# A change to a kernel

A Trainium2 kernel in raw Bass. Each change is traced through the code before it is run; then its result is given, and at the end why.

## The inputs

The reference program's inputs, by name, type and shape:

~~~text
x: float32 [6250, 128]
src: int32 [106250]
dst: int32 [106250]
edge_weight: float32 [106250]
L0_gnn_W1l: float32 [128, 128]
L0_gnn_b1l: float32 [128]
L0_gnn_W1r: float32 [128, 128]
L0_gnn_W2l: float32 [128, 128]
L0_gnn_b2l: float32 [128]
L0_gnn_W2r: float32 [128, 128]
L1_gnn_W_conv: float32 [128, 64]
L1_gnn_b_conv: float32 [64]
L1_gnn_W_lin: float32 [64, 128]
L1_gnn_b_lin: float32 [128]
L2_gnn_W1: float32 [128, 128]
L2_gnn_b1: float32 [128]
L2_gnn_W2: float32 [128, 128]
L2_gnn_b2: float32 [128]
L3_gnn_batch_ptr: int32 [11]
L3_gnn_W: float32 [3, 4, 128, 128]
L3_gnn_bias: float32 [3, 128]
L3_gnn_gamma: float32 [3, 128]
L3_gnn_beta: float32 [3, 128]
~~~

## The kernel

This version passes the check below. Parts that the changes do not touch are left out, as marked.

~~~python
import concourse.bass as bass
from concourse import mybir
from contextlib import ExitStack
import itertools
F32 = mybir.dt.float32
I32 = mybir.dt.int32
BF16 = mybir.dt.bfloat16
ALU = mybir.AluOpType
ACT = mybir.ActivationFunctionType
P = 128
N, D, E = 6250, 128, 106250
D1 = 64
TILES = -(-N // P)
LAST = N - (TILES - 1) * P
CHUNKS = 832
STEPS = CHUNKS + TILES - 1
# ... lines 17 to 21 left out
RING = 64
# ... lines 23 to 25 left out
GT = 7
# ... lines 27 to 29 left out
HOPS = 3
LAYERS = 3
LINKS = 16
STAGES = 5
assert RING >= AHEAD + 32 and RING >= NQ + TILES - 1 and STEPS % BODY == 0
assert CHUNKS % RING == 0 and TILES % GT == 0
CHP = 36
STP = CHP
MIX = 16
BIAS = 16
QS = 8
RB = 3
HOTS = 27
HB = 3
WIN = 64
LOWS = [min(max((15 * c - 56) >> 1, 0), 2 * P - WIN) for c in range(CHP)]
LEAD, TRAIL = 6, 8
GAP = 4
FAR = 8
QUOTA = [0, 161, 80, 150, 141]
SLOTS = 6
UNIT = 4
ZQ = 2
NEAR = 40
WIDE = 680
WALK = 15
# ... lines 56 to 59 left out
class Split:
    def __init__(self, sparse, dense, lead=LEAD, trail=TRAIL, gap=GAP, last=GAP):
        self.sparse, self.dense, self.lead, self.trail = sparse, dense, lead, trail
        self.ns = sum(sparse)
        assert self.ns + sum(dense) == TILES and not any(w % 2 for w in sparse)
        self.starts = [sum(dense[:k]) for k in range(len(dense) + 1)]
        self.pairs = self.ns // 2
        self.batches = self.pairs * STP // HB
        self.mm = sum(dense) * TILES
        self.beats = self.mm // 11
        order = [(-(-sum(dense[:k + 1]) * TILES * self.beats // self.mm) - 1, 0, self.ns + self.starts[k], w, k)
                 for k, w in enumerate(dense)]
        order += [(self.beat_of(sum(sparse[:q + 1]) // 2 * STP // HB - 1), 1, sum(sparse[:q]), w, q)
                  for q, w in enumerate(sparse)]
        self.order = sorted(order)
        self.ng = len(order)
        self.rank = {(o[1], o[4]): r for r, o in enumerate(self.order)}
        self.turns = [self.order[0][0] + 1]
        for o in self.order[1:-1]:
            self.turns.append(max(o[0] + 1, self.turns[-1] + gap))
        self.turns.append(max(self.order[-1][0] + 1, self.turns[-1] + last))
        self.zeros = 7 * (len(dense) - 1) + -(-TILES // (28 if dense[-1] == 1 else 7))
        self.zeros_short = 4 * len(dense)
# ... lines 83 to 98 left out
EARLY = Split([4, 4], [4] * 9 + [3, 2], 12, 8)
LATE = Split([4, 4, 4, 4, 2], [4] * 7 + [3], 9, -2, last=2)
SECOND = Split([4, 4], [4] * 9 + [3, 2], 12, 8, FAR, FAR)
SPLITS = [FIRST, SECOND] + [EARLY] * 3 + [LATE] * 9
CUTS = [0, 3, 7, len(EARLY.dense)]
# ... lines 104 to 120 stand in the diff
PAIR0 = [sum(p.pairs for p in SPLITS[:a]) for a in range(STG + 1)]
BEAT0 = [sum(p.beats for p in SPLITS[:a]) for a in range(STG + 1)]
UNIT0 = [sum(len(SPLITS[i].dense) * FROM[i].ng for i in range(a)) for a in range(STG + 1)]
DENSE = [(a, k) for a in range(STG) for k in range(len(SPLITS[a].dense))]
SPARSE = [(a, q) for a in range(STG) for q in range(len(SPLITS[a].sparse))]
DENSE_AT = {g: i for i, g in enumerate(DENSE)}
SPARSE_AT = {g: i for i, g in enumerate(SPARSE)}
MOST = max(p.pairs for p in SPLITS)
NS = TILES - 1
# ... lines 130 to 134 left out
BOUNDS = [(max(0, 17 * P * n - 1500) // (P * P), min((17 * P * n + 1500) // (P * P), CG - 1)) for n in range(1, TILES)]
SPAN = CHP - WALK
WB = SPAN // HB
# ... lines 138 to 151 left out
    return sum(SPLITS[i].ng for i in (1, 2, 4, 7, 10) if i < a) + (r * 2 if a == STG - 1 else r)
def xo_turn(a, r):
    return sum(SPLITS[i].ng for i in (0, 1, 2, 3, 4, 7, 10) if i < a) + r
# ... lines 155 to 157 left out
    return sum(SPLITS[i].ng for i in range(a) if turns_back(KINDS[i])) + r
ROWS = ["L0_gnn_b1l", "L0_gnn_b2l", "L1_gnn_b_lin", "L2_gnn_b1", "L2_gnn_b2"]
SQUARE = ["L0_gnn_W1l", "L0_gnn_W1r", "L0_gnn_W2l", "L0_gnn_W2r"]
def program(nc, A, out):
    ctx = ExitStack()
    with ctx:
# ... lines 164 to 167 left out
        def sem(name):
            return ctx.enter_context(nc.semaphore(name))
# ... lines 170 to 176 left out
        counts = nc.dram_tensor("counts", (len(EARLY.dense) * P, TILES * 512), BF16, kind="Internal").ap()
        weights = nc.dram_tensor("weights", (len(LATE.dense) * P, TILES * 512), F32, kind="Internal").ap()
# ... lines 179 to 183 left out
        deg_sums = sb("deg_sums", [P, TILES + 1, 2])
        degs = deg_sums[:, 1:TILES + 1, :]
        rcnt = sb("rcnt", [P, TILES])
        dinv = sb("dinv", [P, 2, TILES])
# ... lines 188 to 201 left out
        same = sb("same", [P, NC])
        lane_idx = [sb(f"lane_idx{i}", [P, p.lane], I32) for i, p in enumerate(LISTS)]
        lane_val = [sb(f"lane_val{i}", [P, p.lane], F32 if i == NC else BF16) for i, p in enumerate(LISTS)]
        f_src = sb("f_src", [P, MOST * CHP], I32)
        f_wgt = sb("f_wgt", [P, MOST * CHP])
        f_dst = sb("f_dst", [P, TILES, SPAN])
# ... lines 208 to 213 left out
        f_dst_flat = f_dst[:, :, :].rearrange("p t c -> p (t c)")
# ... lines 215 to 223 left out
        d2sq = sb("d2sq", [P, TILES])
# ... lines 225 to 236 left out
        hot = sb("hot", [P, SPAN, P])
# ... lines 238 to 257 left out
        w3 = sb("w3", [P, LAYERS * (HOPS + 1), D])
# ... lines 259 to 265 left out
        iota = sb("iota", [P, P])
# ... lines 267 to 274 left out
        oflat = acc[:, :, :].rearrange("p t d -> p (t d)")
# ... lines 276 to 288 left out
        after = [3584 + 7 * sum(p.width for p in LISTS[:i]) for i in range(NC + 1)]
        lanes = [[rflat[:, at + i * p.width:at + (i + 1) * p.width] for i in range(7)] for p, at in zip(LISTS[:NC], after)]
        assert after[NC] <= SLOTS * UNIT * 512 and 7 * LISTS[NC].width <= CHP * D
        lanes.append([tabs[:, i * LISTS[NC].width:(i + 1) * LISTS[NC].width] for i in range(7)])
        below = hot[:, 0:12, :].rearrange("p h d -> p (h d)")
        rows_at = RBLOCKS * P
        rows_d = tabs[:, 0:rows_at].rearrange("p (k e) -> p k e", e=P)
        rows_w = tabs[:, rows_at:2 * rows_at].rearrange("p (k e) -> p k e", e=P)
# ... lines 297 to 305 stand in the diff
        t_bank = [pwide[:, 1024 + i * 512:1536 + i * 512] for i in range(2)]
        o_bank = [pwide[:, 2048 + i * 512:2560 + i * 512] for i in range(2)]
        def names(text):
            return [sem(n) for n in text.split()]
        (in_edges, in_x, in_w, g_const, v_nat, pad_out, p_walk, v_walk, walk_dma, v_steps, p_tabs, v_tabs,
         v_chain, a_deg) = names(
            "in_edges in_x in_w g_const v_nat pad_out p_walk v_walk walk_dma v_steps p_tabs v_tabs v_chain a_deg")
        landed = [sem(f"landed{q}") for q in range(NQ)]
        idx_staged, pe_step, hot_ready, acc_done = names("idx_staged pe_step hot_ready acc_done")
# ... lines 315 to 318 left out
        v_group = sem("v_group")
        window_rows, v_unfit, p_unfit, g_lows = names("window_rows v_unfit p_unfit g_lows")
        lanes_in, p_flag, v_flag, lanes_ready, x_copied, kept = names(
            "lanes_in p_flag v_flag lanes_ready x_copied kept")
        zeroed_counts, zeroed_weights = ([sem(f"zeroed_{m}{i}") for i in range(ZQ)] for m in ("counts", "weights"))
        back = sem("back")
        norm_rdy, norm_ps, norm_turned, narrow_ps = names("norm_rdy norm_ps norm_turned narrow_ps")
        acc_final = sem("acc_final")
        v_same, e_out, lanes_free, w_nat = names("v_same e_out lanes_free w_nat")
        scattered = [sem(f"scattered{q}") for q in range(QS)]
        v_begun, off_ready, fast_rows, p_fast, v_x, in_h, fast_go, parts_rdy = names(
            "v_begun off_ready fast_rows p_fast v_x in_h fast_go parts_rdy")
        chunk_in = [sem(f"chunk_in{c}") for c in range(CHP)]
        unit_in = [sem(f"unit_in{i}") for i in range(SLOTS)]
        (unit_used, hot_built, batch_done, x_rdy, rows_out, z_done, f_zt_ps, f_zt_done, f_h_ps, f_h_done,
         lin_done, po_done, f_var, f_sd, xo_rdy, fin_rdy, f_chain, f_kept, f_back, f_out) = names(
# ... lines 335 to 342 left out
        class Way:
            steps = STEPS
# ... lines 345 to 360 left out
        def zero(eng, split, matrix_, zeroed, deep):
            for i in range(split.zeros):
# ... lines 363 to 365 left out
                of = matrix_[min(g, len(split.dense) - 1) * P:(min(g, len(split.dense) - 1) + 1) * P, :]
                if split.dense[-1] > 1 or g < len(split.dense) - 1:
                    eng.dma_start(of[:, h * 3584:(h + 1) * 3584], zflat).then_inc(zeroed[i % deep], 16)
# ... lines 369 to 405 left out
        def _(sp):
            d, s, w = A["dst"], A["src"], A["edge_weight"]
            k6 = 6 * P
            def natural(nat, a):
                sp.dma_start(nat[:, 0:6, :], a[0:k6 * P].rearrange("(k p e) -> p k e", p=P, e=P)).then_inc(in_edges, 16)
                sp.dma_start(nat[0:FULL - k6, 6, :], a[k6 * P:FULL * P].rearrange("(p e) -> p e", e=P)).then_inc(in_edges, 16)
                sp.dma_start(nat[FULL - k6:FULL - k6 + 1, 6, 0:REST],
# ... lines 413 to 434 stand in the diff
            for i, at in enumerate([p.edge0 for p in LISTS] + [p.edge0 + p.lane * P for p in LISTS[:NC - 1]]):
                sp.dma_start(first_dst[:, i:i + 1], d[at:at + 1].rearrange("(p e) -> p e", p=1)).then_inc(lanes_in, 16)
            for to, a, tail in ((e_dst, d, pad_i), (e_src, s, zflat.bitcast(I32)), (e_wgt, w, zflat)):
                sp.dma_start(to[0:E].rearrange("(p e) -> p e", p=50), a.rearrange("(p e) -> p e", p=50)).then_inc(e_out, 16)
                sp.dma_start(to[E:EDGES].rearrange("(p e) -> p e", p=P), tail[:, 0:66]).then_inc(e_out, 16)
            sp.dma_start(xres[:, 0:TILES - 1, :],
                         A["x"][0:(TILES - 1) * P, :].rearrange("(t p) d -> p t d", p=P)).then_inc(in_x, 16)
            sp.dma_start(xres[0:LAST, TILES - 1, :], A["x"][(TILES - 1) * P:N, :]).then_inc(in_x, 16)
            def load_h():
                sp.dma_start(hcur[:, 0:TILES - 1, :],
                             A["x"][0:(TILES - 1) * P, :].rearrange("(t p) d -> p t d", p=P)).then_inc(in_h, 16)
                sp.dma_start(hcur[0:LAST, TILES - 1, :], A["x"][(TILES - 1) * P:N, :]).then_inc(in_h, 16)
            def fast():
                sp.wait_ge(lanes_free, 1)
                lane_load(lanes[NC][1].bitcast(I32), d, LISTS[NC])
                lane_load(lanes[NC][4].bitcast(I32), s, LISTS[NC])
                lane_load(lanes[NC][6], A["edge_weight"], LISTS[NC])
# ... lines 452 to 467 stand in the diff
                            first, nb = FROM[a].order[u][2], FROM[a].order[u][3]
                            if a == STAGES and n < UNIT0[a] + SLOTS:
# ... lines 470 to 475 left out
                            to = (room_short if a < STAGES else room)[:, n % SLOTS, 0:nb * w * P].rearrange("p (b n) -> p b n", b=nb)
                            sp.dma_start(to, of[:, first:first + nb, 0:w * P]).then_inc(unit_in[n % SLOTS], 16)
                sp.wait_ge(f_out, (LATE.ng + (LATE.dense[-1] > 1)) * 16)
            def whole(way):
# ... lines 480 to 490 left out
                sp.wait_ge(in_x, 32)
                sp.dma_start(table_v, xres[:, :, :]).then_inc(x_copied, 16)
                def dense(way, a, kind, layer):
                    rows_in = {0: hcur, 1: acc, 2: acc, 3: acc, "hop1": ring, "hop2": ring}.get(kind)
                    with sp.Fori(0, GROUPS) as g:
# ... lines 496 to 498 left out
                        sp.dma_start(table_v[:, bass.ds(g * GT, GT), :], from_).then_inc(table_done, 16)
# ... lines 500 to 513 left out
                for g in range(GROUPS):
                    sp.wait_ge(tb_ready, total * GROUPS + g + 1)
                    lo, hi = g * GT, min((g + 1) * GT, TILES - 1)
                    sp.dma_start(out_v[:, lo:hi, :], acc[:, lo:hi, :]).then_inc(out_done, 16)
                sp.dma_start(out[(TILES - 1) * P:N, :], acc[0:LAST, TILES - 1, :]).then_inc(out_done, 16)
# ... lines 519 to 521 left out
        def _(pool):
            pool.iota(iota_i[:, :], pattern=[[1, P]], base=0, channel_multiplier=0).then_inc(g_const, 1)
            pool.iota(ci[:, :], pattern=[[P, CG]], base=0, channel_multiplier=1).then_inc(g_const, 1)
            pool.iota(step_i, pattern=[[1, STEPS]], base=0, channel_multiplier=0).then_inc(g_const, 1)
            pool.memset(ones[:, :], 1.0).then_inc(g_const, 1)
            pool.memset(ident[:, :], 0.0).then_inc(g_const, 1)
            pool.wait_ge(g_const, 5)
            pool.affine_select(out=ident[:, :], in_=ident[:, :], compare_op=ALU.not_equal, fill=1.0, base=0,
                               pattern=[[-1, P]], channel_multiplier=1).then_inc(g_const, 1)
# ... lines 531 to 548 stand in the diff
                scatter(0, i)
            pool.wait_ge(off_ready, 1)
            pool.wait_ge(e_out, 96)
            blocks = [(k, rows_d.bitcast(I32), e_dst) for k in range(RBLOCKS)]
            blocks += [(k, rows_w, e_wgt) for k in range(RBLOCKS)] + [(k, rows_s.bitcast(I32), e_src) for k in range(WBLOCKS)]
            for k, rows_, pad in blocks:
                n = min(RB * CHP, (PAIRS - 1 - k * RB) * CHP + MIX + 3)
                runs = pad.rearrange("(e a) -> e a", a=1)
                pool.indirect_dma_start(out=rows_[0:n, k, :], out_offset=None, in_=runs[:, :],
                                        in_offset=bass.IndirectOffsetOnAxis(ap=off_i[0:n, k:k + 1], axis=0)
                                        ).then_inc(window_rows if pad is e_dst and k < WBLOCKS else fast_rows, 16)
            def fast():
                for i in range(AHEAD_OF_ROWS, LISTS[0].lane):
                    scatter(0, i)
                for which in range(1, NC):
                    pool.wait_ge(lanes_ready, which + 1)
                    wait_zeroed(pool, zeroed_counts, ZQ, 4 * CUTS[which + 1])
# ... lines 566 to 569 left out
                for a, p in enumerate(SPLITS):
# ... lines 571 to 573 left out
                    if a == 1:
                        wait_zeroed(pool, zeroed_weights, 1, LATE.zeros)
                    put = 0
                    for c in range(p.pairs * CHP):
                        pair, slot = divmod(c, CHP)
                        if PAIR0[a] + pair > 0:
                            freed = (PAIR0[a] + pair - 1) * STP + slot
                            pool.wait_ge(batch_done, freed // HB + 1)
                        if a and c % 2 == 0 and pace(a, c) > 0:
                            pool.wait_ge(unit_used, UNIT0[a] + pace(a, c))
                        pool.indirect_dma_start(out=ring_f[:, slot, :], out_offset=None, in_=rows_from[:, :],
                                                in_offset=bass.IndirectOffsetOnAxis(ap=f_src[:, c:c + 1], axis=0)
                                                ).then_inc(chunk_in[slot], 16)
                        while 0 < a < STAGES and put * p.pairs * CHP < (c + 1) * (QUOTA[a] - WINDOW):
                            scatter(NC, sum(QUOTA[:a]) + put)
                            put += 1
                    while 0 < a < STAGES and put < QUOTA[a]:
# ... lines 591 to 598 stand in the diff
                    for rows_, pad in ((dstep, dst_pad), (wstep, wgt_pad)):
                        pool.indirect_dma_start(out=rows_[:, k, :], out_offset=None, in_=pad[:, :],
                                                in_offset=bass.IndirectOffsetOnAxis(ap=chunk_idx[:, k:k + 1], axis=0)
                                                ).then_inc(walk_dma, 16)
                stages(pool, way, gather)
            def gather(way, a, kind, layer):
# ... lines 605 to 610 left out
                def lap(it, n):
                    for s in range(0, n, SUB):
                        pool.wait_ge(pe_step, way.step(a) + it * RING + (s + SUB - NQ))
                        if s % NQ == 0:
                            pool.wait_ge(idx_staged, a * (way.chunks // NQ) + it * (RING // NQ) + (s // NQ + 1))
                        pool.sem_inc(pool_go, 1)
                        for c in range(s, s + SUB):
                            pool.indirect_dma_start(out=ring[:, c, :], out_offset=None, in_=table[:, :],
                                                    in_offset=bass.IndirectOffsetOnAxis(ap=stage[:, c:c + 1], axis=0)
                                                    ).then_inc(landed[c % NQ], 16)
                laps, rest = divmod(way.chunks, RING)
# ... lines 622 to 813 left out
        def _(pe):
            pe.wait_ge(g_const, 6)
            pe.wait_ge(v_begun, 1)
            pe.matmul(pstep[1][:, 2:3 + NS], ones[:, :], begun[:, :], start=True, stop=True).then_inc(p_flag, 1)
            pe.wait_ge(v_unfit, 1)
            pe.wait_ge(v_same, NC)
# ... lines 820 to 824 left out
            for i in range(4):
                last = pe.transpose(pstep[0][:, i * P:(i + 1) * P], wraw[:, i, :], ident[:, :])
            last.then_inc(p_tabs, 1)
            slots = [pe.alloc_register(f"pe_slot{j}") for j in range(BODY)]
            def tables_and_degrees():
                pe.wait_ge(fast_rows, 2 * RBLOCKS * 16)
                pe.wait_ge(v_walk, 1)
                for k in range(RBLOCKS):
                    n = min(RB * CHP, (PAIRS - 1 - k * RB) * CHP + MIX + 3)
                    at = k // 4 * 512 + k % 4 * RB * CHP
                    pe.transpose(pwide[:, at:at + n], rows_df[0:n, k, :], ident[0:n, 0:n])
                    last = pe.transpose(pwide[:, 1536 + at:1536 + at + n], rows_w[0:n, k, :], ident[0:n, 0:n])
                    if k * RB < MOST:
# ... lines 838 to 855 stand in the diff
                    for k in range(CG):
                        pe.matmul(pT[:, half * 512:half * 512 + STEPS // 2], ones[:, :],
                                  ge[:, k, half * (STEPS // 2):(half + 1) * (STEPS // 2)], start=(k == 0), stop=(k == CG - 1))
                for s in range(CG):
                    n = min(P, STEPS - s * P)
                    for k in range(CG):
                        last = pe.matmul(pT[0:n, 1024 + s:1025 + s], ge[:, k, s * P:s * P + n], ones[:, 0:1],
                                         start=(k == 0), stop=(k == CG - 1))
                last.then_inc(p_tabs, 1)
                pe.wait_ge(w_nat, 2)
                for k in range(CG):
                    last = pe.transpose(pO[:, k * P:(k + 1) * P], snat[:, k, :], ident[:, :])
                last.then_inc(p_tabs, 1)
                pe.wait_ge(v_walk, 2)
                for k in range(CG):
                    last = pe.transpose(pT[:, k * P:(k + 1) * P], dstep[:, k, :], ident[:, :])
                last.then_inc(p_tabs, 1)
                for k in range(CG):
                    last = pe.transpose(pT[:, 1024 + k * P:1024 + (k + 1) * P], wstep[:, k, :], ident[:, :])
                last.then_inc(p_tabs, 1)
                pe.sem_inc(pe_step, STEP0)
                pe.wait_ge(v_tabs, 1)
                with pe.Fori(0, STEPS // BODY) as it:
                    for j in range(BODY):
                        if j % BATCH == 0:
                            pe.wait_ge(hot_ready, it * (BODY // BATCH) + (j // BATCH + 1))
                            pe.sem_inc(pe_go, 1)
                            pe.wait_ge(acc_done, it * BODY + (ACC0 + j - (BATCH - 1)))
# ... lines 884 to 886 left out
                        pe.matmul(o[:, 1:2], hot[:, j, :], wgt[:, bass.ds(it * BODY + j, 1)], start=True, stop=True
                                  ).then_inc(pe_step, 1)
            def step(way, a, it, j, gathers):
                if j % BATCH == 0:
                    pe.wait_ge(hot_ready, way.built(a) + it * (BODY // BATCH) + (j // BATCH + 1))
                    pe.wait_ge(acc_done, way.added(a) + it * BODY + (j - (BATCH - 1)))
                if gathers:
                    pe.wait_ge(landed[j % NQ], (a * (way.chunks // NQ) + it + j // NQ + 1) * 16)
                pe.sem_inc(pe_go, 1)
                slot = pe.snap(slots[j], min_val=0, max_val=RING - 1)
                pe.matmul(pstep[j // BATCH % 2][:, j % BATCH * D:(j % BATCH + 1) * D], hot[:, j, :],
                          ring[:, bass.ds(slot, 1), :], start=True, stop=True).then_inc(pe_step, 1)
            def load_slots(it):
                for q in range(0, BODY, 4):
                    pe.load(slots[q:q + 4], slot_row[0:1, bass.ds(it * (BODY) + q, 4)])
            def walk(way, a, gathers, lo, hi):
                with pe.Fori(lo, hi) as it:
                    load_slots(it)
                    for j in range(BODY):
# ... lines 906 to 912 stand in the diff
                        if a == STAGES and b == 0:
                            posts(BEAT0[a])
# ... lines 915 to 1071 left out
            def dense(way, a, kind, layer):
# ... lines 1073 to 1075 left out
                with pe.Fori(0, GROUPS) as g:
# ... lines 1077 to 1091 left out
                    for j in range(GT):
# ... lines 1093 to 1101 left out
                        else:
# ... lines 1103 to 1105 left out
                            last = pe.matmul(o, z, w3[:, bass.ds(layer * (HOPS + 1) + k, 1), :],
                                             start=(k != 1), stop=True)
                    last.then_inc(o_ps, 1)
# ... lines 1109 to 1113 left out
        def _(dve):
            V = nc.vector
            count = [0]
            def link(ins):
                count[0] += 1
                ins.then_inc(v_chain, 1)
                dve.wait_ge(v_chain, count[0])
# ... lines 1121 to 1135 left out
            link(V.tensor_single_scalar(spare_i[:, 2:3], spare_i[:, 0:1], 7, ALU.bitwise_and))
            link(V.tensor_copy(spare[:, :], spare_i[:, 1:3]))
            link(V.tensor_scalar(spare[:, 0:1], spare[:, 0:1], float(N), None, ALU.add))
# ... lines 1139 to 1184 stand in the diff
                apart = float(CUTS[which] * 512) if which < NC else 0.0
                link(V.tensor_scalar(l_f1, l_f1, spare[:, 1:2], apart, ALU.add, ALU.add))
                link(V.tensor_scalar(l_dst, l_dst, float(-(LATE if which == NC else EARLY).ns * P), None, ALU.add))
                if which == NC - 1:
                    link(V.tensor_scalar(l_dst2, l_dst, float(EARLY.starts[-2] * P), float(P), ALU.is_ge, ALU.mult))
# ... lines 1190 to 1205 left out
                link(V.tensor_scalar(l_f1, l_f1, float(TILES), None, ALU.mult))
                link(V.tensor_tensor(l_f0, l_f0, l_f1, ALU.add))
                link(V.tensor_tensor(l_f0, l_f0, l_dst2, ALU.add))
                link(V.tensor_copy(l_si, l_f0))
                link(V.tensor_single_scalar(l_hi, l_si, 9, ALU.logical_shift_left))
# ... lines 1211 to 1217 stand in the diff
            V.memset(from_[:, 0:1], 0.0)
            for lo in range(CG):
                at = [n for n, w in enumerate(BOUNDS) if w[0] == lo]
                if at:
                    V.memset(from_[:, at[0] + 1:at[-1] + 2], float(lo * P * P))
            for (lo, hi) in sorted(set(BOUNDS)):
                at = [n for n, w in enumerate(BOUNDS) if w == (lo, hi)]
# ... lines 1225 to 1227 left out
            for n0 in range(0, NS, 6):
                some = range(n0, min(n0 + 6, NS))
                for i, n in enumerate(some):
                    lo, hi = BOUNDS[n]
# ... lines 1232 to 1234 left out
                for i, n in enumerate(some):
                    ins = V.reduce_sum(begun[:, n + 1:n + 2], below[:, i * 2 * P:i * 2 * P + (BOUNDS[n][1] - BOUNDS[n][0] + 1) * P],
                                       axis=mybir.AxisListType.X)
                link(ins)
            dve.sem_inc(v_begun, 1)
            dve.wait_ge(lanes_in, 16 * LOADS)
# ... lines 1241 to 1248 left out
            lo, mid, hi = begun[0:1, 0:2 * full:2], begun[0:1, 1:2 * full:2], begun[0:1, 2:2 * full + 1:2]
# ... lines 1250 to 1325 left out
            def tables():
                dve.wait_ge(fast_rows, 2 * RBLOCKS * 16)
                last = MIX + 3
                dve.wait_ge(g_lows, CHP)
                V.tensor_copy(rows_df[0:RB * CHP, 0:RBLOCKS - 1, :], rows_d[0:RB * CHP, 0:RBLOCKS - 1, :].bitcast(I32))
                V.tensor_copy(rows_df[0:last, RBLOCKS - 1, :], rows_d[0:last, RBLOCKS - 1, :].bitcast(I32))
                V.tensor_copy(rows_sf[0:RB * CHP, :, :], rows_s[0:RB * CHP, :, :].bitcast(I32)).then_inc(v_walk, 1)
# ... lines 1333 to 1339 stand in the diff
                for t in range(TILES):
                    p, side = divmod(t, 2)
# ... lines 1342 to 1367 stand in the diff
                V.memset(wnat, 0.0).then_inc(w_nat, 1)
                V.memset(chunk_idx[:, :], 0)
                dve.sem_inc(post_done, 1)
                dve.sem_inc(tb_free, 1)
                dve.sem_inc(acc_done, ACC0)
# ... lines 1373 to 1381 left out
                for k in range(CG):
                    last = V.tensor_scalar(ge[:, k, :], step_f, cf[:, k:k + 1], None, ALU.is_ge)
                last.then_inc(p_walk, 1)
# ... lines 1385 to 1428 left out
            def walk(stepped, added, lo, hi, weighted, to_all, width):
                with dve.Fori(lo, hi) as it:
                    for q in range(0, BODY, 4):
                        dve.load(tiles[q % 8:q % 8 + 4], tile_row[0:1, bass.ds(it * BODY + q, 4)])
                        for j in range(q, q + BATCH):
# ... lines 1434 to 1437 left out
                            if j == q:
                                dve.wait_ge(pe_step, stepped + it * BODY + (j + BATCH))
                            dve.wait_ge(acc_done, added + it * BODY + (j + 1))
                            dve.sem_inc(dve_go, 1)
                            to = to_all[:, bass.ds(tile, 1), :]
                            c = j % BATCH * width
                            V.tensor_tensor(to, to, pstep[j // BATCH % 2][:, c:c + width].rearrange("p (a d) -> p a d", a=1),
                                            ALU.add).then_inc(acc_done, 1)
                dve.wait_ge(acc_done, added + (hi * BODY + 1))
                dve.sem_inc(dve_go, 1)
            def degrees():
                link(V.tensor_scalar(rcnt[:, :], degs[:, :, 0], 1.0, None, ALU.max))
                link(V.reciprocal(rcnt[:, :], rcnt[:, :]))
                link(V.tensor_scalar(degs[:, :, 0], degs[:, :, 0], 1.0, None, ALU.add))
                d2 = degs[:, :, :].rearrange("p t c -> p c t")
                link(V.tensor_scalar(dmask[:, :, :], d2, 0.0, None, ALU.is_gt))
                link(V.tensor_scalar(dinv[:, :, :], dmask[:, :, :], -1.0, 1.0, ALU.mult, ALU.add))
                link(V.tensor_tensor(dtmp[:, :, :], d2, dmask[:, :, :], ALU.mult))
                link(V.tensor_tensor(dtmp[:, :, :], dtmp[:, :, :], dinv[:, :, :], ALU.add))
                dve.sem_inc(v_steps, 2)
                dve.wait_ge(a_deg, 1)
                link(V.reciprocal(dinv[:, :, :], dtmp[:, :, :]))
                link(V.tensor_tensor(dinv[:, :, :], dinv[:, :, :], dmask[:, :, :], ALU.mult))
            def wide(col):
# ... lines 1462 to 1469 left out
            def split_up(to, x):
                rest = rest_of[:, 0:x.shape[1], 0:x.shape[2]]
                then(V.tensor_copy(to(0), x))
                then(V.tensor_tensor(rest, x, to(0), ALU.subtract))
                then(V.tensor_copy(to(1), rest))
# ... lines 1475 to 1480 stand in the diff
                    then(ins)
                dve.sem_inc(parts_rdy, 1)
# ... lines 1483 to 1496 stand in the diff
                        if n >= HOTS // HB:
                            dve.wait_ge(batch_done, n - HOTS // HB + 1)
                        for i in range(HB):
                            ins = one_hot(a, batch * HB + i)
# ... lines 1501 to 1509 left out
            def one_hot(a, s):
                pair, c = divmod(s, CHP)
                to, at = windows[:, (BATCH0[a] * HB + s) % HOTS, :], f_win[:, pair, c:c + 1]
# ... lines 1513 to 1516 left out
            def post(a, r):
# ... lines 1518 to 1528 left out
                if 1 <= G <= GROUP0[STAGES - 1] + 1:
                    dve.wait_ge(rows_out, min(G, GROUP0[STAGES - 1]) * 16)
                dve.wait_ge(lin_done, G + 1)
                rest = t_bank[1][:, 0:w * P].rearrange("p (t d) -> p t d", d=D)
# ... lines 1533 to 1794 left out
~~~

## The check

Each version is built for the chip and then run in the instruction-level simulator with its race detector on. The run must end, and the outputs must be finite and agree with the reference within bounds. A version can fail by a data race, a semaphore race, a deadlock, NaN or inf, wrong values, a read of memory that it has not written, or a refusal by the build. The simulator fills memory that was never written with NaN and refuses most reads of bytes that still belong to an earlier tile.

## Change 1, to the kernel above

~~~diff
--- before.py
+++ after.py
@@ -104,17 +104,18 @@
 NC = len(CUTS) - 1
 AHEAD_OF_ROWS = 90
 class Lanes:
-    def __init__(self, chunk0, chunk1, laps, lo, hi):
-        self.edge0, self.lane, self.laps, self.lo, self.hi = chunk0 * P, chunk1 - chunk0, laps, lo, hi
-        self.lap = self.lane // laps
-        self.width = self.lane + max(self.lap, NEAR + 1)
-        assert self.lane % laps == 0 and NEAR < self.lap
-LISTS = [Lanes(chunk0, chunk1, 5, (EARLY.ns + 4 * CUTS[i]) * P, min((EARLY.ns + 4 * CUTS[i + 1]) * P, N))
+    def __init__(self, chunk0, chunk1, lo, hi):
+        self.edge0, self.lane, self.lo, self.hi = chunk0 * P, chunk1 - chunk0, lo, hi
+        self.width = NEAR + self.lane + NEAR + 1
+        assert NEAR < self.lane <= self.edge0
+LISTS = [Lanes(chunk0, chunk1, (EARLY.ns + 4 * CUTS[i]) * P, min((EARLY.ns + 4 * CUTS[i + 1]) * P, N))
          for i, (chunk0, chunk1) in enumerate(((132, 347), (334, 619), (607, CHUNKS)))]
-LISTS.append(Lanes(300, CHUNKS, 7, LATE.ns * P, N))
-LOADS = 4 * (NC - 1) + 8 + 2 * NC
-def landed_by(which, q):
-    return sum(p.lap for p in LISTS[:which] if q < p.laps)
+LISTS.append(Lanes(300, CHUNKS, LATE.ns * P, N))
+LOADS = 6 * (NC - 1) + 10 + 2 * NC
+MORE_LOADS = 15
+SCATTER0 = [sum(p.lane for p in LISTS[:i]) for i in range(len(LISTS) + 1)]
+def landed_by(n, q):
+    return len(range(q, n, QS))
 FROM = [SPLITS[max(a - 1, 0)] for a in range(STG)]
 GROUP0 = [sum(p.ng for p in SPLITS[:a]) for a in range(STG + 1)]
 BATCH0 = [sum(p.batches for p in SPLITS[:a]) for a in range(STG + 1)]
@@ -297,9 +298,15 @@
         rows_s = tabs[:, 2 * rows_at:2 * rows_at + 3 * P].rearrange("p (k e) -> p k e", e=P)
         rows_df = tabs[:, 2 * rows_at + 3 * P:3 * rows_at + 3 * P].rearrange("p (k e) -> p k e", e=P)
         rows_sf = tabs[:, 3 * rows_at + 3 * P:3 * rows_at + 6 * P].rearrange("p (k e) -> p k e", e=P)
-        degree_of = oflat[:, 1792:1792 + 2 * TILES * SPAN].rearrange("p (c a) -> p c a", a=2)
+        steps = TILES * SPAN
+        degree_of = oflat[:, 1792:1792 + 2 * steps].bitcast(BF16).rearrange("p (c a) -> p c a", a=4)
+        walk_wgt, walk_rest = (oflat[:, 1792 + i * steps:1792 + (i + 1) * steps] for i in (2, 3))
+        assert 1792 + 4 * steps <= TILES * D
+        hot_tile = [hot[:, :, :].rearrange("p s d -> p (s d)")[:, i * SPAN * 64:(i + 1) * SPAN * 64].bitcast(BF16).rearrange(
+            "p (s d) -> p s d", d=P) for i in range(2)]
         pstep = [pb(f"pstep{i}", [P, 512]) for i in range(2)]
         pwide = pb("pwide", [P, 3072])
+        deg_bank = pstep[0]
         pT = pwide[:, 0:2048]
         pO = pwide[:, 2048:3072]
         dense_bank = [pwide[:, i * 512:(i + 1) * 512] for i in range(2)]
@@ -413,22 +420,25 @@
                              a[FULL * P:E].rearrange("(p e) -> p e", p=1)).then_inc(in_edges, 16)
             def lane_load(to, a, p):
                 whole_ = min((E - p.edge0) // p.lane, P)
-                rest, n = E - p.edge0 - whole_ * p.lane, NEAR + 1
+                rest, n, at = E - p.edge0 - whole_ * p.lane, NEAR + 1, NEAR + p.lane
                 rows_ = a[p.edge0:p.edge0 + whole_ * p.lane].rearrange("(p t) -> p t", t=p.lane)
-                sp.dma_start(to[0:whole_, 0:p.lane], rows_).then_inc(lanes_in, 16)
+                sp.dma_start(to[0:whole_, NEAR:at], rows_).then_inc(lanes_in, 16)
+                ahead = min(whole_ + 1, P)
+                rows_ahead = a[p.edge0 - p.lane:p.edge0 + (ahead - 1) * p.lane].rearrange("(p t) -> p t", t=p.lane)
+                sp.dma_start(to[0:ahead, 0:NEAR], rows_ahead[:, p.lane - NEAR:p.lane]).then_inc(lanes_in, 16)
                 if whole_ == P:
                     rows_ = a[p.edge0 + p.lane:p.edge0 + (P + 1) * p.lane].rearrange("(p t) -> p t", t=p.lane)
-                    sp.dma_start(to[:, p.lane:p.lane + n], rows_[:, 0:n]).then_inc(lanes_in, 16)
+                    sp.dma_start(to[:, at:at + n], rows_[:, 0:n]).then_inc(lanes_in, 16)
                     return
-                sp.dma_start(to[0:whole_ - 1, p.lane:p.lane + n], rows_[1:whole_, 0:n]).then_inc(lanes_in, 16)
+                sp.dma_start(to[0:whole_ - 1, at:at + n], rows_[1:whole_, 0:n]).then_inc(lanes_in, 16)
                 last = a[E - rest:E].rearrange("(p t) -> p t", p=1)
-                sp.dma_start(to[whole_ - 1:whole_, p.lane:p.lane + min(rest, n)], last[:, 0:min(rest, n)]).then_inc(lanes_in, 16)
-                sp.dma_start(to[whole_:whole_ + 1, 0:rest], last).then_inc(lanes_in, 16)
+                sp.dma_start(to[whole_ - 1:whole_, at:at + min(rest, n)], last[:, 0:min(rest, n)]).then_inc(lanes_in, 16)
+                sp.dma_start(to[whole_:whole_ + 1, NEAR:NEAR + rest], last).then_inc(lanes_in, 16)
             sp.wait_ge(v_nat, 1)
             lane_load(lanes[0][1].bitcast(I32), d, LISTS[0])
             lane_load(lanes[0][4].bitcast(I32), s, LISTS[0])
             natural(dnat_i, d)
-            sp.wait_ge(lanes_in, 64)
+            sp.wait_ge(lanes_in, 96)
             for i in range(1, NC):
                 lane_load(lanes[i][1].bitcast(I32), d, LISTS[i])
                 lane_load(lanes[i][4].bitcast(I32), s, LISTS[i])
@@ -452,16 +462,16 @@
                 wait_zeroed(sp, zeroed_counts, ZQ, EARLY.zeros_short)
                 zero(sp, LATE, weights, zeroed_weights, 1)
                 sp.wait_ge(lanes_ready, NC)
-                sp.wait_ge(fast_go, 1)
+                sp.wait_ge(parts_rdy, 1)
                 for a in range(STG):
                     m = weights if a >= STAGES else counts
                     for q in range(QS):
                         if a == STAGES:
-                            sp.wait_ge(scattered[q], landed_by(NC + 1, q) * 16)
+                            sp.wait_ge(scattered[q], landed_by(SCATTER0[NC + 1], q) * 16)
                     for k, w in enumerate(SPLITS[a].dense):
                         for q in range(QS):
                             if a == 0 and k in CUTS:
-                                sp.wait_ge(scattered[q], landed_by(CUTS.index(k) + 1, q) * 16)
+                                sp.wait_ge(scattered[q], landed_by(SCATTER0[CUTS.index(k) + 1], q) * 16)
                         of = m[k * P:(k + 1) * P, :].rearrange("p (b n) -> p b n", n=512)
                         for u in range(FROM[a].ng):
                             n = unit_turn(a, k, u)
@@ -531,18 +541,10 @@
             for c in range(CHP):
                 pool.memset(lows[:, :, c:c + 1], float(LOWS[c])).then_inc(g_lows, 1)
             def scatter(which, i):
-                p, m = LISTS[which], (weights if which == NC else counts).rearrange("s (n a) -> (s n) a", a=1)
-                r, q = divmod(i, p.laps)
-                beside = (q + 1) % p.laps
-                if r or which:
-                    if landed_by(which, q) + r:
-                        pool.wait_ge(scattered[q], (landed_by(which, q) + r) * 16)
-                    if landed_by(which, beside) + r + (q == p.laps - 1):
-                        pool.wait_ge(scattered[beside], (landed_by(which, beside) + r + (q == p.laps - 1)) * 16)
-                at = q * p.lap + r
+                m = (weights if which == NC else counts).rearrange("s (n a) -> (s n) a", a=1)
                 pool.indirect_dma_start(
-                    out=m, out_offset=bass.IndirectOffsetOnAxis(ap=lane_idx[which][:, at:at + 1], axis=0),
-                    in_=lane_val[which][:, at:at + 1], in_offset=None).then_inc(scattered[q], 16)
+                    out=m, out_offset=bass.IndirectOffsetOnAxis(ap=lane_idx[which][:, i:i + 1], axis=0),
+                    in_=lane_val[which][:, i:i + 1], in_offset=None).then_inc(scattered[(SCATTER0[which] + i) % QS], 16)
             pool.wait_ge(lanes_ready, 1)
             wait_zeroed(pool, zeroed_counts, ZQ, 4 * CUTS[1])
             for i in range(AHEAD_OF_ROWS):
@@ -591,8 +593,8 @@
                         scatter(NC, sum(QUOTA[:a]) + put)
                         put += 1
             def whole(way):
-                for q in range(LISTS[0].laps):
-                    pool.wait_ge(scattered[q], len(range(q, AHEAD_OF_ROWS, LISTS[0].laps)) * 16)
+                for q in range(QS):
+                    pool.wait_ge(scattered[q], landed_by(AHEAD_OF_ROWS, q) * 16)
                 pool.wait_ge(pad_out, 48)
                 pool.wait_ge(v_walk, 1)
                 for k in range(CG):
@@ -838,18 +840,12 @@
                         at = 1024 + (k + 1) * RB * CHP
                         last = pe.transpose(pwide[:, at:at + n], rows_sf[0:n, k, :], ident[0:n, 0:n])
                 last.then_inc(p_fast, 1)
-                pe.sem_inc(pe_step, WB)
-                with pe.Fori(0, TILES) as it:
+                for t in range(TILES):
+                    pe.wait_ge(hot_ready, t + 1)
                     for j in range(SPAN):
-                        if j == 0:
-                            pe.wait_ge(acc_done, it + 1)
-                        if j % HB == 0:
-                            pe.wait_ge(hot_ready, it * WB + (j // HB + 1))
-                        ins = pe.matmul(pstep[0][:, 0:2], hot[:, j, :],
-                                        degree_of[:, bass.ds(it * SPAN + j, 1), :].rearrange("p c a -> p (c a)"),
+                        ins = pe.matmul(deg_bank[:, t * 4:t * 4 + 4], hot_tile[t % 2][:, j, :], degree_of[:, t * SPAN + j, :],
                                         start=j == 0, stop=j == SPAN - 1)
-                        if j % HB == HB - 1:
-                            ins.then_inc(pe_step, 1)
+                    ins.then_inc(pe_step, 1)
             def general():
                 pe.wait_ge(p_walk, 1)
                 for half in range(2):
@@ -906,7 +902,6 @@
                         step(way, a, it, j, gathers)
             def fast():
                 tables_and_degrees()
-                pe.wait_ge(fast_go, 1)
                 pe.wait_ge(parts_rdy, 1)
                 for a, p in enumerate(SPLITS):
                     for b in range(p.beats):
@@ -1139,46 +1134,43 @@
             link(V.tensor_scalar(spare[:, 1:2], spare[:, 1:2], 160.0, None, ALU.mult))
             def summed(which):
                 p, val = LISTS[which], lane_val[which][:, :]
-                (dst, eq, src, key, mask, part) = (v[:, 0:p.lane + NEAR + 1] for v in lanes[which][0:6])
+                dst, eq, src, key, mask, lost = lanes[which][0:6]
+                mid = slice(NEAR, NEAR + p.lane)
                 link(V.tensor_copy(dst, eq.bitcast(I32)))
                 link(V.tensor_copy(src, mask.bitcast(I32)))
-                eq, part = eq[:, 0:p.lane], part[:, 0:p.lane]
-                def laps_of(v):
-                    return v.rearrange("p (q l) -> p q l", q=p.laps)
-                v3, eq3, part3 = laps_of(val), laps_of(eq), laps_of(part)
-                link(V.tensor_scalar(key, dst, dst[:, 0:1], None, ALU.subtract))
+                link(V.tensor_scalar(key, dst, dst[:, NEAR:NEAR + 1], None, ALU.subtract))
                 if which < NC:
                     link(V.tensor_scalar(mask, dst, float(N), None, ALU.is_lt))
-                    link(V.tensor_tensor(eq, dst[:, 0:p.lane], dst[:, NEAR + 1:], ALU.is_equal))
-                    link(V.tensor_scalar(part, key[:, 0:p.lane], float(WIDE), None, ALU.is_ge))
-                    link(V.tensor_tensor(eq, eq, part, ALU.add))
-                    link(V.tensor_tensor(eq, eq, mask[:, 0:p.lane], ALU.mult))
-                    V.reduce_sum(same[:, which:which + 1], eq, axis=mybir.AxisListType.X).then_inc(v_same, 1)
+                    link(V.tensor_tensor(eq[:, mid], dst[:, mid], dst[:, 2 * NEAR + 1:], ALU.is_equal))
+                    link(V.tensor_scalar(lost[:, mid], key[:, mid], float(WIDE), None, ALU.is_ge))
+                    link(V.tensor_tensor(eq[:, mid], eq[:, mid], lost[:, mid], ALU.add))
+                    link(V.tensor_tensor(eq[:, mid], eq[:, mid], mask[:, mid], ALU.mult))
+                    V.reduce_sum(same[:, which:which + 1], eq[:, mid], axis=mybir.AxisListType.X).then_inc(v_same, 1)
                     dve.wait_ge(v_same, which + 1)
                     link(V.memset(val, 1.0))
                 else:
                     wide = lanes[NC][6]
-                    link(V.tensor_copy(val, wide[:, 0:p.lane]))
+                    link(V.tensor_copy(val, wide[:, mid]))
                 link(V.scalar_tensor_tensor(key, key, float(TILES * P), src, ALU.mult, ALU.add))
-                if which == NC:
-                    w3, far3 = laps_of(wide[:, 0:p.lane]), laps_of(wide[:, p.lap:p.lap + p.lane])
+                link(V.memset(lost, 0.0))
                 for k in range(1, NEAR + 1):
-                    inner, outer = slice(0, p.lap - k), slice(p.lap - k, p.lap)
-                    link(V.tensor_tensor(eq, key[:, 0:p.lane], key[:, k:k + p.lane], ALU.is_equal))
-                    add3 = eq3
+                    n = NEAR + p.lane
+                    link(V.tensor_tensor(eq[:, 0:n], key[:, 0:n], key[:, k:k + n], ALU.is_equal))
+                    add = eq
                     if which == NC:
-                        V.tensor_tensor(part3[:, :, inner], eq3[:, :, inner], w3[:, :, inner], ALU.mult)
-                        link(V.tensor_tensor(part3[:, :, outer], eq3[:, :, outer], far3[:, :, 0:k], ALU.mult))
-                        add3 = part3
-                    link(V.tensor_tensor(v3[:, :, k:p.lap], v3[:, :, k:p.lap], add3[:, :, inner], ALU.add))
-                    link(V.tensor_tensor(v3[:, :, outer], v3[:, :, outer], add3[:, :, outer], ALU.add))
+                        add = mask
+                        link(V.tensor_tensor(mask[:, mid], eq[:, mid], wide[:, NEAR + k:NEAR + k + p.lane], ALU.mult))
+                    V.tensor_tensor(val, val, add[:, mid], ALU.add)
+                    link(V.tensor_tensor(lost[:, mid], lost[:, mid], eq[:, NEAR - k:NEAR - k + p.lane], ALU.add))
             def place(which):
                 p, val = LISTS[which], lane_val[which][:, :]
-                l_dst, l_dst2, l_src, l_f0, l_f1, l_i5, l_i6 = (v[:, 0:p.lane] for v in lanes[which][0:7])
+                l_dst, l_dst2, l_src, l_f0, l_f1, l_i5, l_i6 = (v[:, NEAR:NEAR + p.lane] for v in lanes[which][0:7])
                 l_si, l_hi, l_di, l_lo = (v.bitcast(I32) for v in (l_dst, l_src, l_i5, l_i6))
                 link(V.tensor_scalar(l_f0, l_dst, float(p.hi), None, ALU.is_lt))
                 link(V.tensor_scalar(l_f1, l_dst, float(p.lo), None, ALU.is_ge))
                 link(V.tensor_tensor(l_f0, l_f0, l_f1, ALU.mult))
+                link(V.tensor_scalar(l_i5, l_i5, 0.5, None, ALU.is_lt))
+                link(V.tensor_tensor(l_f0, l_f0, l_i5, ALU.mult))
                 link(V.tensor_tensor(val, val, l_f0, ALU.mult))
                 link(V.tensor_single_scalar(l_lo, step_i[:, 0:p.lane], 255, ALU.bitwise_and))
                 link(V.tensor_copy(l_f1, l_lo))
@@ -1211,7 +1203,7 @@
                 link(V.tensor_single_scalar(l_lo, l_di, 511, ALU.bitwise_and))
                 link(V.tensor_tensor(lane_idx[which][:, :], l_hi, l_lo, ALU.add))
                 dve.sem_inc(lanes_ready, 1)
-            dve.wait_ge(lanes_in, 16 * 4)
+            dve.wait_ge(lanes_in, 16 * 6)
             summed(0)
             place(0)
             V.memset(begun[:, 0:1], 0.0)
@@ -1333,7 +1325,7 @@
                 dve.wait_ge(v_walk, 1)
                 V.memset(degree_of[:, :, 0], 1.0)
                 V.memset(f_dst[:, TILES - 1, :], float(PAD_DST))
-                link(V.memset(degree_of[:, (TILES - 1) * SPAN:TILES * SPAN, 1], 0.0))
+                link(V.memset(walk_wgt[:, (TILES - 1) * SPAN:TILES * SPAN], 0.0))
                 dve.wait_ge(p_fast, 1)
                 V.tensor_copy(f_src[:, :], pwide[:, 1024 + RB * CHP:1024 + RB * CHP + MOST * CHP])
                 V.tensor_copy(f_wgt[:, :], pwide[:, 1536:1536 + MOST * CHP])
@@ -1342,26 +1334,29 @@
                     k = p // RB
                     n = SPAN if t < TILES - 1 else MIX + 3
                     at = k // 4 * 512 + k % 4 * RB * CHP + p % RB * CHP + side * WALK
-                    V.tensor_copy(degree_of[:, t * SPAN:t * SPAN + n, 1], pwide[:, 1536 + at:1536 + at + n])
+                    V.tensor_copy(walk_wgt[:, t * SPAN:t * SPAN + n], pwide[:, 1536 + at:1536 + at + n])
                     ins = V.tensor_scalar(f_dst[:, t, 0:n], pwide[:, at:at + n], float(t * P), None, ALU.subtract)
                     if side == 0 and p < MOST:
                         ins = V.scalar_tensor_tensor(f_win[:, p, :], pwide[:, at:at + CHP], float(t * P), lows[:, 0, :],
                                                      ALU.subtract, ALU.subtract)
                 link(ins)
             def degree_walk():
-                with dve.Fori(0, TILES) as it:
-                    for b in range(WB):
-                        dve.wait_ge(pe_step, it * WB + (b + 1))
-                        for j in range(b * HB, (b + 1) * HB):
-                            ins = V.tensor_scalar(hot[:, j, :], iota[:, :], f_dst_flat[:, bass.ds(it * SPAN + j, 1)], None,
-                                                  ALU.is_equal)
-                        ins.then_inc(hot_ready, 1)
-                        if b == 1:
-                            dve.wait_ge(pe_step, it * WB + WB)
-                            V.tensor_copy(deg_sums[:, bass.ds(it, 1), :],
-                                          pstep[0][:, 0:2].rearrange("p (a d) -> p a d", a=1)).then_inc(acc_done, 1)
-                dve.wait_ge(pe_step, (TILES + 1) * WB)
-                link(V.tensor_copy(deg_sums[:, TILES, :], pstep[0][:, 0:2]))
+                link(V.tensor_copy(degree_of[:, :, 1], walk_wgt))
+                link(V.tensor_tensor(walk_rest, walk_wgt, degree_of[:, :, 1], ALU.subtract))
+                link(V.tensor_copy(degree_of[:, :, 2], walk_rest))
+                link(V.tensor_tensor(degree_of[:, :, 3], walk_rest, degree_of[:, :, 2], ALU.subtract))
+                nodes = iota[:, :].rearrange("p (a d) -> p a d", a=1).broadcast_to([P, SPAN, P])
+                for t in range(TILES):
+                    if t >= 2:
+                        dve.wait_ge(pe_step, t - 1)
+                    of = f_dst[:, t, :].rearrange("p (s a) -> p s a", a=1).broadcast_to([P, SPAN, P])
+                    V.tensor_tensor(hot_tile[t % 2], nodes, of, ALU.is_equal).then_inc(hot_ready, 1)
+                dve.wait_ge(pe_step, TILES)
+                sums = walk_wgt[:, 0:4 * TILES].rearrange("p (t a) -> p t a", a=4)
+                link(V.tensor_copy(sums, deg_bank[:, 0:4 * TILES].rearrange("p (t a) -> p t a", a=4)))
+                V.tensor_copy(degs[:, :, 0], sums[:, :, 0])
+                link(V.tensor_tensor(degs[:, :, 1], sums[:, :, 2], sums[:, :, 3], ALU.add))
+                link(V.tensor_tensor(degs[:, :, 1], degs[:, :, 1], sums[:, :, 1], ALU.add))
             def general():
                 dve.wait_ge(fast_rows, 2 * RBLOCKS * 16)
                 V.memset(snat_i, 0)
@@ -1475,6 +1470,10 @@
                 return V.tensor_tensor(to(2), rest, to(1), ALU.subtract)
             def fast():
                 tables()
+                degree_walk()
+                degrees()
+                link(V.tensor_tensor(d2sq[:, :], dinv[:, 1, :], dinv[:, 1, :], ALU.mult))
+                dve.sem_inc(fast_go, 1)
                 dve.wait_ge(in_x, 32)
                 for at in range(0, TILES, 7):
                     ins = split_up(lambda k: part_of(0, k)[:, at:at + 7, :], xres[:, at:at + 7, :])
@@ -1483,14 +1482,9 @@
                 V.memset(lanes[NC][1].bitcast(I32), PAD_DST)
                 V.memset(lanes[NC][4].bitcast(I32), 0)
                 V.memset(lanes[NC][6], 0.0).then_inc(lanes_free, 1)
-                dve.wait_ge(lanes_in, 16 * (LOADS + 12))
+                dve.wait_ge(lanes_in, 16 * (LOADS + MORE_LOADS))
                 summed(NC)
                 place(NC)
-                degree_walk()
-                degrees()
-                link(V.tensor_tensor(d2sq[:, :], dinv[:, 1, :], dinv[:, 1, :], ALU.mult))
-                dve.wait_ge(in_x, 32)
-                dve.sem_inc(fast_go, 1)
                 for a, p in enumerate(SPLITS):
                     for batch in range(p.batches):
                         n = BATCH0[a] + batch
~~~

### Trace

1. The hunks, in order.
- Constants: `Lanes` loses `laps`/`lap`, and width becomes `NEAR + lane + NEAR + 1`. `LOADS`, `MORE_LOADS`, `SCATTER0` and `landed_by(n, q)` are set.
- Views: `degree_of` becomes bf16 with 4 columns, with `walk_wgt`/`walk_rest` in `oflat`, two bf16 `hot_tile`s in `hot`, and `deg_bank = pstep[0]`.
- SP `lane_load`: data starts at column NEAR, with an extra load for the columns ahead. First wait is 96.
- SP fast: `parts_rdy` replaces `fast_go`, and `scattered` counts are partial by `SCATTER0`.
- Pool `scatter`: all waits removed, semaphore `(SCATTER0 + i) % QS`.
- Pool `whole`: waits over QS.
- PE degree walk: unrolled, bf16. PE fast: `fast_go` wait removed.
- DVE: `summed`/`place` with `lost`, the `lanes_in` wait, `tables`, `degree_walk`, and the order in `fast`.

2. Do the load counts agree? List 0: edge0 = 16896, lane = 215; (106250-16896)/215 > 128, so `whole_` = 128 and there are 3 loads per array, 6 for two: 96 = 16*6. List 1 also gives 6. List 2: edge0 = 77696, lane = 225, 28554/225 gives 126 rows, so 5 loads per array, 10. `first_dst` adds 4 + 2 = 6. So `LOADS` = 6*2+10+6 = 28, as moved. List NC: 67850/532 gives 127 rows, 5 loads times 3 = 15 = `MORE_LOADS`. The ahead slice ends at 38400+127*532 = 105964, inside E. Counts agree.

3. Do the lanes fit? Widths are 296, 366 and 306, sum 968; 3584 + 6776 = 10360 <= 12288. NC: 613*7 = 4291 <= 4608. `oflat`: 1792 + 4*49*21 = 5908 <= 6272. `hot_tile` 1 ends at f32 column 2*21*64 = 2688 = 21*128. All fit. What else used `acc` between columns 3850 and 5908 on the fast path stands in left-out lines.

4. Is `summed` right? At k, `eq[:, 0:n]` reads key up to NEAR+lane+k <= width-1. `val` adds `eq[mid]` (later twins), and `lost` adds `eq[:, NEAR-k:]`, the element k earlier. The first of a set of twins takes the whole sum; later ones get lost > 0. `place` keeps `l_i5 < 0.5`, where index 5 is `lost`. For NC, `mask` is overwritten only after `src` was copied from it. The unlinked `val` add reads the linked `eq` or `mask`, and the linked `lost` add follows it in the queue before anything overwrites them. Values hold.

5. Degree walk on PE and DVE. Trip t=0: DVE writes `hot_tile[0]`, hot_ready 1; PE runs 21 matmuls into columns 0..3, pe_step 1. t=2: DVE waits `pe_step, t - 1` = 1, so tile 0 has been consumed. t=48 waits 47; the last wait is 49. The PE waits hot_ready t+1. The removed `sem_inc(pe_step, WB)` and `acc_done` waits leave together with their DVE partners.
The 49 groups share one bank of 196 columns. Each `start` clears the bank's bits, yet every earlier group is already closed, and the Trainium skill (PSUM) says clearing touches bits, not data. DVE reads only after pe_step = 49, so no bank collision arises there.

6. Are the new operands legal and written? bf16 stationary [128,128], bf16 moving [128,4], fp32 output. `degree_of` columns 1..3 are written with links from `walk_wgt`, which `tables` fills or zeroes; column 0 is memset. Three bf16 parts hold the fp32 weight. `sums` overwrites `walk_wgt` after the PE is finished. Closed.

7. Moving `degree_walk` ahead of `parts_rdy` makes `parts_rdy` follow `fast_go`, so dropping the `fast_go` waits on PE and SP loses no order. `degrees()` waits `a_deg`; ScalarE's side is left out, so whether it wants something later from DVE cannot be read.

8. Scatter. Previously each scatter waited until the earlier one on its own `scattered[q]` had landed, plus its neighbour: one DMA in flight per semaphore. Now `scatter` issues with no wait. Twins no longer collide on a real cell, by step 4. What of the discarded entries?
Their source node is `spare[:, 0]` and their destination is `(step & 255) + spare[:, 1] + apart`, with `spare[:, 1]` = (bits of 0..7)*160. If the 0..7 value is p & 7, which the left-out lines that fill `spare_i[:, 0:1]` would settle, p=0 with i=160 and p=1 with i=0 name the same spare column; list 0 begins at chunk 132, about 4 chunks before 136, so both are out of range there. Two DMAs with no wait between them in `scatter` would then write the same cell, both with value 0. A write-write overlap is possible, but the spare row and its address rest on left-out lines.

9. The waits on `scattered`. SP, at a=0, k=0: `sp.wait_ge(scattered[q], landed_by(SCATTER0[1], q) * 16)`. SCATTER0[1] = 215; for q=0, range(0,215,8) has 27 entries, so the value is 432. Pool issues list 0, then list 1 on the same eight semaphores: list 1's i=1 has 216 % 8 = 0, so it increments `scattered[0]` as well.
What holds list 1 back until list 0 has landed? Printed: `pool.wait_ge(lanes_ready, which + 1)` and `wait_zeroed(...)`. Neither waits for all of list 0's scatters. Lines 566-569 are left out, yet unchanged; a wait there built on the old `landed_by` counts would not fit the new ones. The old order came from inside `scatter`, now deleted.

10. Does another edge order SP's wait before list 1's issue? SP waits `lanes_ready, NC` and `parts_rdy`, both DVE increments, and neither printed chain on DVE waits for `scattered`. Nor does Pool wait on SP's passing. So 27 increments of 16 on `scattered[0]` can be 26 from list 0 and one from list 1. The Trainium skill (DMA) states that DMAs in flight on one semaphore can satisfy a count before the earlier one has fully landed, and asks for one semaphore per in-flight slot.

11. Same at k=3: SCATTER0[2] = 500, while list 2 may be in flight on the same semaphores. The consequence is `sp.dma_start(to, of[...])` reading `counts` rows with list 0 or list 1 entries not yet landed: a DRAM race behind the same wait. At a=STAGES the wait is for all 1257 scatters, a total that only the full set meets. The `whole` wait for 90 is also a total on that path.

12. The surrounding kernel separates such cases: `sp.wait_ge(lanes_in, 96)` before more loads use that semaphore, `window_rows` split from `fast_rows`, and `chunk_in[slot]` gated by `batch_done`. After the change `scattered` is the one counter with partial waits and several DMAs in flight.

13. Weighing. Loads, space, sums, degree matmuls and bank use close. The main fault is the partial count on `scattered[q]` at k=0 and k=3, which list 1 or list 2 increments can meet. The order is missing on every schedule, though in time the scatters may well have landed before SP gets there. The spare-cell overlap of step 8 would be a data race second to it and less certain. The forecast is a semaphore race, with a pass remaining possible if same-queue scatters count as ordered.

Verdict before the run: it fails with a semaphore race (chance of passing: 35 in 100).

### Result

The version failed with a semaphore race.

~~~text
SemaphoreRace: SP (I-234) waits for semaphore $172 scattered0 >= 432, which can be met by Pool (I-4255) (incremented it to 208), Pool (I-4279) (incremented it to 224), Pool (I-4303) (incremented it to 240), Pool (I-4327) (incremented it to 256), Pool (I-4351) (incremented it to 272), Pool (I-4375) (incremented it to 288), Pool (I-4399) (incremented it to 304), Pool (I-4423) (incremented it to 320), Pool (I-4447) (incremented it to 336), Pool (I-4471) (incremented it to 352), Pool (I-4495) (incremented it to 368), Pool (I-4519) (incremented it to 384), Pool (I-4543) (incremented it to 400), Pool (I-4567) (incremented it to 416), Pool (I-4591) (incremented it to 432) and also by Pool (I-4255) (incremented it to 208), Pool (I-4279) (incremented it to 224), Pool (I-4303) (incremented it to 240), Pool (I-4327) (incremented it to 256), Pool (I-4351) (incremented it to 272), Pool (I-4375) (incr
~~~

## Trying a fix

Step 9 found it: SP's wait for `scattered0 >= 432` counts list 0's 27 scatters, and list 1's entry 216 also increments `scattered[0]`. The printed alternative is cut off. One wait inside `scatter` orders each reuse after the earlier increments, for every list, and spaces the step 8 overlaps too.

~~~diff
--- before.py
+++ after.py
@@ -543,4 +543,7 @@
             def scatter(which, i):
                 m = (weights if which == NC else counts).rearrange("s (n a) -> (s n) a", a=1)
+                n = SCATTER0[which] + i
+                if n >= QS:
+                    pool.wait_ge(scattered[n % QS], landed_by(n, n % QS) * 16)
                 pool.indirect_dma_start(
                     out=m, out_offset=bass.IndirectOffsetOnAxis(ap=lane_idx[which][:, i:i + 1], axis=0),
~~~

Scatter 216 now waits for `scattered[0]` at 432, so its increment follows the 27 that SP counts; the waits at k=3 and k=7 close alike. Each wait is for a total already issued, so no deadlock follows. Discarded entries that share a spare cell likely lie at least 96 scatters apart, beyond the eight in flight. A second fault in the reordered degree walk or in left-out users of `acc` or `hot` remains possible. Chance of passing: 72 in 100.

The patched version passed the check.

The pass confirms that waiting inside `scatter` before a semaphore is reused orders the increments that SP does not count after those that it counts; the patched version was not run on a chip. It cures the fault with more order than needed, since waits at list boundaries would be enough against the semaphore race, and gives up having more than eight scatters in flight. That it "spaces the step 8 overlaps too" rests on left-out lines, as does the forecast's distance of 96.

## Why change 1 failed

For a wait for at least a count, an increment that it did not count is safe when ordered after the wait, or after the increments that it counted. Here neither held. The Trainium skill's DMA page gives the chip side: a partial count shared by DMAs in flight does not say which have landed. Before the change, `scatter` waited on its own semaphore for every earlier scatter there. On a chip SP could read `counts` before an entry lands; harm is possible, not run.

The trace in hindsight. Steps 9 and 10 decided it and hold, and the result supports step 9's reading that the left-out lines 566-569 hold no saving wait. Step 11 stops at k=3, though k=7 also waits for a partial total, 725 of 1257 scatters; whether other waits order it in the failing version was not traced. Step 12's "the one counter" is unproved, since other counters' lines are left out.

Step 8's spare-cell overlap rests on left-out lines. The failing run reported no data race, but it stopped at the semaphore race, and the patched version keeps the addresses and adds a wait. So no run shown settles whether unwaited scatters would collide, and the chip question stays open. The closings of steps 2 to 7 agree with the patched version's pass, which keeps those lines.

To carry over. When a change removes waits between DMAs that share rotating semaphores, check each remaining wait for a partial count: increments that it does not count must come after the wait or after those it counts, or the wait must be for all that will ever be added.
